# Mixed expert tiles: quarter-tile hidden layer computed row-major with column tiling, copied out by ScalarE and transposed back

A Trainium2 kernel in raw Bass, reviewed for correctness before it was run.

## The reference

~~~python
import numpy as np
import jax
import jax.numpy as jnp
def _softmax(x, axis=-1):
    return jax.nn.softmax(x, axis=axis)
def _gelu(x):
    return jax.nn.gelu(x, approximate=True)
def _silu(x):
    return jax.nn.silu(x)
def _sigmoid(x):
    return jax.nn.sigmoid(x)
def _layernorm(x, axis=-1, eps=1e-05):
    m = jnp.mean(x, axis=axis, keepdims=True)
    v = jnp.var(x, axis=axis, keepdims=True)
    return (x - m) / jnp.sqrt(v + eps)
def _scatter_add(tgt, idx, src, axis=0):
    return tgt.at[idx].add(src)
def _segment_sum(src, seg, n):
    return jax.ops.segment_sum(src, seg, n)
kernel_name = 'mk_flamingo_gated_d1_seqx_r4_9af99c'
def setup_inputs(seed: int=0):
    np.random.seed(seed)
    _w = jnp.asarray
    def _rec_inputs():
        import jax
        import jax.numpy as jnp
        _rk = jax.random.key(seed)
        x = -0.0003929 + 0.9999 * jax.random.normal(jax.random.fold_in(_rk, 1), (8, 256, 256), jnp.float32)
        _lenS = 256 - jax.random.randint(jax.random.fold_in(_rk, 7), (8,), 0, max(1, 256 // 4) + 1, jnp.int32)
        _lenS2 = 120 - jax.random.randint(jax.random.fold_in(_rk, 8), (8,), 0, max(1, 120 // 4) + 1, jnp.int32)
        _ctx_1024P = jax.random.normal(jax.random.fold_in(_rk, 11), (8, 16, 256), jnp.float32)
        _ctx_1024c = jax.random.dirichlet(jax.random.fold_in(_rk, 511), 0.3 * jnp.ones((16,), jnp.float32), (8, 120))
        _ctx_1024t = jnp.einsum('bsk,bkd->bsd', _ctx_1024c, _ctx_1024P)
        _ctx_1024t = _ctx_1024t * jax.lax.rsqrt(jnp.mean(jnp.square(_ctx_1024t)) + 1e-12) * 0.953939
        ctx_1024 = 2.81802e-05 + 1.00001 * (_ctx_1024t + 0.3 * jax.random.normal(jax.random.fold_in(_rk, 611), (8, 120, 256), jnp.float32))
        _g = jax.random.normal(jax.random.fold_in(_rk, 9001), (2, 1), jnp.float32)
        _g = jnp.sign(_g) * jnp.maximum(jnp.abs(_g), 1.0) + (_g == 0) * 1.0
        g_xattn = _g[0]
        g_ffn = _g[1]
        return (x, ctx_1024, g_xattn, g_ffn)
    x, ctx_1024, g_xattn, g_ffn = _rec_inputs()
    def _L0_xattn_setup():
        import jax, jax.numpy as jnp
        import numpy as np
        QUERY_DIM = 256
        HIDDEN_DIM = 256
        key = jax.random.key(seed)
        k1, k2, k3, k4 = jax.random.split(key, 4)
        query = jax.random.normal(k1, (8, 512, QUERY_DIM), dtype=jnp.float32)
        info = jax.random.normal(k2, (8, 512, HIDDEN_DIM), dtype=jnp.float32)
        bound = 1.0 / np.sqrt(QUERY_DIM)
        W = jax.random.uniform(k3, (HIDDEN_DIM, QUERY_DIM), jnp.float32, -bound, bound)
        b = jax.random.uniform(k4, (HIDDEN_DIM,), jnp.float32, -bound, bound)
        return {'query': query, 'info': info, 'W': W, 'b': b}
    _L0_xattn_all = _L0_xattn_setup()
    _L0_xattn_in = {k: v for k, v in _L0_xattn_all.items() if k in ('W', 'b')}
    del _L0_xattn_all
    def _L0_ffn_setup():
        import jax, jax.numpy as jnp
        import numpy as np
        N_HEADS = 4
        key = jax.random.key(seed)
        k1, k2, k3, k4 = jax.random.split(key, 4)
        dmodel, n_experts, expert_size = (256, 64, 128)
        B, S = (4, 512)
        x = jax.random.normal(k1, (B, S, dmodel), dtype=jnp.float32)
        expert_sel = jax.random.normal(k2, (n_experts, dmodel), dtype=jnp.float32) * dmodel ** (-0.5)
        keys = jax.random.normal(k3, (n_experts, dmodel, expert_size), dtype=jnp.float32) * dmodel ** (-0.5)
        values = jax.random.normal(k4, (n_experts, expert_size, dmodel), dtype=jnp.float32) * (n_experts * expert_size) ** (-0.5)
        return {'x': x, 'expert_sel': expert_sel, 'keys': keys, 'values': values}
    _L0_ffn_all = _L0_ffn_setup()
    _L0_ffn_in = {k: v for k, v in _L0_ffn_all.items() if k in ('expert_sel', 'keys', 'values')}
    del _L0_ffn_all
    return {'x': x, 'ctx_1024': ctx_1024, 'g_xattn': g_xattn, 'g_ffn': g_ffn, 'L0_xattn_W': _L0_xattn_in['W'], 'L0_xattn_b': _L0_xattn_in['b'], 'L0_ffn_expert_sel': _L0_ffn_in['expert_sel'], 'L0_ffn_keys': _L0_ffn_in['keys'], 'L0_ffn_values': _L0_ffn_in['values']}
def reference(x, ctx_1024, g_xattn, g_ffn, L0_xattn_W, L0_xattn_b, L0_ffn_expert_sel, L0_ffn_keys, L0_ffn_values):
    import jax
    import jax.numpy as jnp
    def _L0_xattn_ref(query, info, W, b):
        import jax, jax.numpy as jnp
        import numpy as np
        QUERY_DIM = 256
        HIDDEN_DIM = 256
        q = jnp.einsum('bsq,hq->bsh', query, W) + b
        scores = jax.nn.softmax(jnp.einsum('bsh,bmh->bsm', q, info), axis=-1)
        return jnp.einsum('bsm,bmh->bsh', scores, info)
    def _L0_ffn_ref(x, expert_sel, keys, values):
        import jax, jax.numpy as jnp
        import numpy as np
        N_HEADS = 4
        B, S, d = x.shape
        n_experts = keys.shape[0]
        xf = x.reshape(-1, d)
        N = xf.shape[0]
        logits = xf @ expert_sel.T
        sel = jax.nn.sigmoid(logits)
        sel_val, sel_idx = jax.lax.top_k(sel, N_HEADS)
        gates = jnp.zeros((N, n_experts), dtype=x.dtype)
        gates = gates.at[jnp.arange(N)[:, None], sel_idx].set(sel_val)
        h = jnp.einsum('nd,kde->nke', xf, keys)
        scores = jax.nn.relu(h) * gates[:, :, None]
        out = jnp.einsum('nke,kev->nv', scores, values)
        return out.reshape(B, S, -1)
    x = x + jnp.tanh(g_xattn[0]) * _L0_xattn_ref(_layernorm(x, axis=-1), ctx_1024, L0_xattn_W, L0_xattn_b)
    x = x + jnp.tanh(g_ffn[0]) * _L0_ffn_ref(_layernorm(x, axis=-1), L0_ffn_expert_sel, L0_ffn_keys, L0_ffn_values)
    return x
_drawn_inputs = setup_inputs
def setup_inputs(seed=0):
    import zlib
    import numpy as np
    out = dict(_drawn_inputs(seed))
    spreads = {}
    factors = {}
    for name, (base, spread) in spreads.items():
        noise = np.random.default_rng([zlib.crc32(name.encode()), seed]).standard_normal(out[name].shape)
        drawn = base * np.exp(spread * noise) if base else spread * noise
        out[name] = jnp.asarray(drawn.astype(out[name].dtype))
    for name, factor in factors.items():
        out[name] = (out[name] * factor).astype(out[name].dtype)
    return out
~~~

## The kernel before

This version passed the check below.

Parts that the change does not touch are left out, as marked.

~~~python
from contextlib import ExitStack
import concourse.bass as bass
from concourse import mybir
from concourse.bass import ds
F32 = mybir.dt.float32
BF16 = mybir.dt.bfloat16
I32 = mybir.dt.int32
U32 = mybir.dt.uint32
ALU = mybir.AluOpType
ACT = mybir.ActivationFunctionType
AX = mybir.AxisListType
P = 128
EPS = 1e-5
TABLES = "natural_log_exp_and_others"
class At:
    def __init__(self, offset, register=None, step=0):
        self.offset, self.register, self.step = offset, register, step
    def __add__(self, n):
        return At(self.offset + n, self.register, self.step)
    def __sub__(self, n):
        return self + -n
    @property
    def value(self):
        return self.offset if self.register is None else self.register * self.step + self.offset
    def div(self, n):
        return At(self.offset // n, self.register, self.step // n)
    def mod(self, n):
        return self.offset % n
def after(engine, semaphore, count, each=1):
    if not isinstance(count, At):
        count = At(count)
    if count.register is None and count.offset <= 0:
        return
    engine.wait_ge(semaphore, count.value * each)
def flamingo_block(nc, x, ctx, g_xattn, g_ffn, w_q, b_q, expert_sel, keys, values, out):
    B, S, D = x.shape
    M = ctx.shape[1]
    E = expert_sel.shape[0]
    F = keys.shape[2]
    K = 4
    N = B * S
    C = D // P
    T = N // P
    TB = S // P
    MS = M + E
    OS = D + E
    W = D + 1
    Q = 4
    H = P // Q
    PITCH = P + N
    NOWHERE = float(1 << 20)
    FR = 2
    FE = 16
    RB = 5
    R = 10
    ALONE = 40
    MIXED = "eeqeeqeeeqeeqeeqe" * 2
    GROUPS = 2
    TILES = ALONE + len(MIXED)
    QUADS = MIXED.count("q")
    GE, GQ = (MIXED.count(kind) // GROUPS for kind in "eq")
    V = 2
    REST = 25
    RING = 3
    PAIRS = R // 2
    UNITS = N * K // H - Q * Q
    SPARE = Q * (QUADS + REST * V)
    PAIR = 2 * M
    PT = 2 * TB
    ADDED = (1, 3, 6, 8, 10, 13)
    LATE = 24
    FREE_KEYS, FREE_VALUES = 56, (50, 61)
    LATE_LOADS = 5
    assert (D, M <= P, F, C, TB, E, N * K) == (2 * P, True, P, 2, 2, 64, 8192)
    assert R == PAIRS * V and TILES % 2 == 0 and REST % PAIRS == 0 and Q * (QUADS + REST * V) >= UNITS
    assert ALONE + MIXED.count("e") == E and E - LATE >= ALONE and ALONE % R == 0 and MIXED[:2] == "ee"
    assert MIXED == MIXED[:len(MIXED) // GROUPS] * GROUPS
    x_batches = x.rearrange("b (p s) d -> p b (s d)", p=P)
    out_tiles = out.rearrange("b (p s) d -> p b s d", p=P)
    x_slots = nc.dram_tensor("x_slots", [E * PITCH, W], F32).ap()
    slot_blocks = x_slots.rearrange("(e b r) w -> e b (r w)", e=E, r=FR)
    y_rows = nc.dram_tensor("y_rows", [N * K, D], F32).ap()
    y_tiles = y_rows.rearrange("(t p k) d -> p t (k d)", p=P, k=K)
    with ExitStack() as stack:
        def sb(name, shape, dt=F32):
            return stack.enter_context(nc.sbuf_tensor(name, shape, dt))
        def sem(name):
            return stack.enter_context(nc.semaphore(name))
        bank = stack.enter_context(nc.psum_tensor("bank", [P, 8, 512], F32))
# ... lines 90 to 98 left out
        padding = late_values[:, LATE * D - FR * W:LATE * D]
        assert C * B * MS + B * M <= (FREE_KEYS - E + LATE) * C * F and B * OS <= (FREE_VALUES[0] - E + LATE) * D
        assert (FREE_VALUES[1] - E + LATE) * D <= LATE * D - FR * W
        shared = sb("shared", [P, 2048])
        wq_sb = shared[:, 0:C * D].rearrange("p (c d) -> p c d", c=C)
        ctxT = shared[:, 512:512 + C * PAIR].rearrange("p (c m) -> p c m", c=C)
        statT = shared[0:2, 1024:1024 + 8 * P].rearrange("p (t n) -> p t n", t=8)
        hidT = shared[:, 0:2 * RING * P].rearrange("p (u n) -> p u n", u=2 * RING)
        routing = sb("routing", [P, Q * C * F])
        keys_now = [shared[:, 2 * RING * P:2 * RING * P + Q * C * F].rearrange("p (a f) -> p a f", a=Q),
                    routing[:].rearrange("p (a f) -> p a f", a=Q)]
        values_now = sb("values_now", [P, 2, Q, D])
# ... lines 111 to 122 left out
        gate_neg = sb("gate_neg", [P, 1])
        ident = sb("ident", [P, P])
        eps_col = sb("eps_col", [P, 1])
        ones_bf = sb("ones_bf", [P, P], BF16)
# ... lines 127 to 135 left out
        stats1 = sb("stats1", [P, T, 6])
        mv1 = sb("mv1", [P, T, 2])
        ln1 = sb("ln1", [P, T])
        rstd1 = sb("rstd1", [P, T])
        xT = sb("xT", [P, 2 * RING, D])
        top_dot = sb("top_dot", [P, T])
        neg_max = sb("neg_max", [P, T])
        probs = sb("probs", [P, 2, M])
        row_sum = sb("row_sum", [P, T])
        inv_sum = sb("inv_sum", [P, T])
        probsT = sb("probsT", [M, 2, P])
        stats2 = sb("stats2", [P, T, 6])
        mv2 = sb("mv2", [P, T, 2])
        ln2 = sb("ln2", [P, T])
        rstd2 = sb("rstd2", [P, T])
        top = sb("top", [P, T, 8])
        top_at = sb("top_at", [P, 2, 8], U32)
        chosen = sb("chosen", [P, 4, K, E], BF16)
        picked = routing[:, 0:2 * K * E].rearrange("p (t k e) -> p t k e", t=2, k=K)
        own_dot, logit, odds, score = (
            routing[:, (K + n) * 2 * E:(K + n + 1) * 2 * E].rearrange("p (t e) -> p t e", t=2) for n in range(4))
        pos_i = sb("pos_i", [P, T * K], I32)
        on_diag = sb("on_diag", [E, E])
        end_at = sb("end_at", [E, 1])
        count_i = sb("count_i", [E, 2], I32)
        units_f = sb("units_f", [E, 1])
        units_bf = sb("units_bf", [E, 1], BF16)
        unit_end = sb("unit_end", [E, 1])
        unit_start = sb("unit_start", [E, 1])
        lead = sb("lead", [E, 1])
        done = sb("done", [E, UNITS])
        unit_of = sb("unit_of", [E, UNITS])
        row_f = sb("row_f", [1, UNITS])
        alone_rows = sb("alone_rows", [1, ALONE], I32)
        mixed_rows = sb("mixed_rows", [1, GROUPS, GE + Q * GQ], I32)
        expert_of = sb("expert_of", [1, SPARE], I32)
        rest_rows = sb("rest_rows", [1, SPARE - Q * QUADS], I32)
        used_i = sb("used_i", [1, 2], I32)
        turns_i = sb("turns_i", [1, 1], I32)
        xg = rows[:, 0:R, :]
        y_sb = rows[:, R:2 * R, 0:D]
        xgT = xT
        yg = keys_sb[:].rearrange("p (t a) f -> p t (a f)", t=T)
        diag = values_sb[:].rearrange("p e d -> p (e d)")[:, 0:(len(ADDED) + 1) * K * P].rearrange(
            "p (t k n) -> p t k n", t=len(ADDED) + 1, k=K)
        pX, pPT, pO, rank_ps = bank[:, 0, 0:D], bank[0:M, 5, 0:P], bank[:, 6, 0:OS], bank[:, 4, 0:E]
        pS, pStat = bank[:, 2, 0:MS], bank[0:2, 3, 0:PT * P]
        ctx_ps = bank[:, 7, 0:C * PAIR]
        pBias, pCS = bank[0:2, 1, 0:PAIR], bank[0:M, 1, 256:256 + 2 * E]
        pSel, pBq = bank[:, 1, 256:256 + C * E], bank[:, 1, 0:C]
        def pT(i): return bank[:, i, :]
        def pH(i): return bank[:, (3, 6, 7)[i], 0:2 * P]
        def pY(i): return bank[:, 4 + i, :]
        def pSum(i): return bank[:, 6 + i, 0:D]
        end_ps, total_ps = bank[0:E, 5, 2 * UNITS:2 * UNITS + 1], bank[0:1, 5, 2 * UNITS + 4:2 * UNITS + 5]
        lead_ps, expert_ps = (bank[0:1, 5, n * UNITS:(n + 1) * UNITS] for n in (0, 1))
        ctx_in = [sem(f"ctx_in{i}") for i in range(B // 2)]
        x_in = [sem(f"x_in{i}") for i in range(B)]
        wq_in, bq_in, sel_in, g_in, weights_in = (sem(f"{n}_in") for n in ("wq", "bq", "sel", "g", "weights"))
        ident_ok, ident_zero, ones_ok, consts_ok, g_exp, g_own, tanh_ok = (
            sem(n) for n in ("ident_ok", "ident_zero", "ones_ok", "consts_ok", "g_exp", "g_own", "tanh_ok"))
        sel_own, sel_ok, sel_T, selT_ok, bq_T, wsum_ok, bq_ok = (
            sem(n) for n in ("sel_own", "sel_ok", "sel_T", "selT_ok", "bq_T", "wsum_ok", "bq_ok"))
        c_T, c_Tc, c_M, c_Mc, c_B, c_Bc, c_S, c_Sc = (
            sem(f"c_{n}") for n in ("T", "Tc", "M", "Mc", "B", "Bc", "S", "Sc"))
        a_stats, a_var, a_ln, a_std, a_rstd, a_st, a_stc = (
            sem(f"a_{n}") for n in ("stats", "var", "ln", "std", "rstd", "st", "stc"))
        a_T, a_Tc, a_S, a_dot, a_max, a_exp, a_PT, a_PTc, a_inv, a_O, a_x2 = (
            sem(f"a_{n}") for n in ("T", "Tc", "S", "dot", "max", "exp", "PT", "PTc", "inv", "O", "x2"))
        b_own, b_u, b_stats, b_var, b_ln, b_rstd, b_odds, b_score, b_top, b_at, b_hot = (
            sem(f"b_{n}") for n in ("own", "u", "stats", "var", "ln", "rstd", "odds", "score", "top", "at", "hot"))
        p_R, p_picked, p_pos, p_row, p_rows = (sem(f"p_{n}") for n in ("R", "picked", "pos", "row", "rows"))
        scattered = [sem(f"scattered{i}") for i in range(RB)]
        padding_ok, padded, late_in = sem("padding_ok"), sem("padded"), sem("late_in")
        r_count, r_own, r_first, r_units, r_end, r_unit, r_block, r_table, gates_ok = (
            sem(n) for n in ("r_count", "r_own", "r_first", "r_units", "r_end", "r_unit", "r_block", "r_table",
                             "gates_ok"))
        xg_in = [sem(f"xg_in{i}") for i in range(PAIRS)]
        e_T, e_Tc, e_H, e_h, e_Y, e_y, e_at, e_keys, e_values = (
            sem(f"e_{n}") for n in ("T", "Tc", "H", "h", "Y", "y", "at", "keys", "values"))
        y_out = [sem(f"y_out{i}") for i in range(PAIRS)]
        yg_in = [sem(f"yg_in{i}") for i in range(4)]
        experts_done, diag_ok, y_sum, y_added, y_mixed, out_done = (
            sem(n) for n in ("experts_done", "diag_ok", "y_sum", "y_added", "y_mixed", "out_done"))
        CONSTS = 11
        TABLE = 4
        block = stack.enter_context(nc.Block())
        def live(t):
            return 0 <= t < T
        own_tiles = [t for t in range(T) if t not in ADDED]
        in_pairs = [(t, u) for t, u in zip(own_tiles[0:-2:2], own_tiles[1:-2:2])]
        mixed_at = {t: 2 * K * (n + 1) for n, pair in enumerate(in_pairs) for t in pair}
        mixed_at |= {T - 2: 2 * K * (len(in_pairs) + 1), T - 1: 2 * K * (len(in_pairs) + 1) + K}
        units = [(0, 1), (1, 2)] + [(b, b + 2) for b in range(2, B, 2)]
        groups = [(0, 2), (2, 4)] + [(t, t + PT) for t in range(PT, T, PT)]
        def unit_of_batch(b):
            return next(n for n, (first, last) in enumerate(units) if first <= b < last)
        def group_of_tile(t):
            return next(n for n, (first, last) in enumerate(groups) if first <= t < last)
        CONTEXT_T = {1: 1, 4: 2, 8: 3}
        CONTEXT_M = {0: 1, 2: 2, 5: 3, 9: 4}
        CONTEXT_BS = {1: 1, 3: 2, 6: 3, 10: 4}
        STAT_T = {1: 1, 3: 2, 6: 3, 10: 4}
        def ahead(t):
            return 0 <= t < 2
        def placed_in(s):
            return [t for t in (s - 3, s - 2) if live(t) and ahead(t) == (t == s - 2)]
        def kind_of(t):
            return "e" if t < ALONE else MIXED[t - ALONE] if t < TILES else "q"
        def expert_at(t):
            return sum(kind_of(s) == "e" for s in range(t))
        def quad_at(t):
            return sum(kind_of(s) == "q" for s in range(t))
        quad_tiles = [t for t in range(TILES) if kind_of(t) == "q"]
        def slots_in(p):
            def landed(pair):
                return sum(16 if kind_of(t) == "e" else 16 * Q for t in (2 * pair, 2 * pair + 1))
            return At(sum(landed(n) for n in range(p.mod(PAIRS), p.offset + 1, PAIRS)), p.register, 2 * 16 * Q)
        def rows_by(p):
            return min(2 * p + 1, p + 2, TILES // 2 - 1) + 1
        def hidden_by(p):
            return min(p + 1, TILES // 2 - 1) + 1
        def begun(by, p):
            return range(by(p - 1) if p else 0, by(p))
        def rest_used(eng):
            eng.wait_ge(r_table, TABLE)
            return nc.values_load_multi_w_load_instructions(
                used_i[0:1, 1:2], engines=[eng.engine], min_val=0, max_val=REST * V,
                skip_runtime_bounds_check_because="it follows from a sum over experts of ceil((count - P) / H)")[1][0]
        def block_experts(eng, quad, quads):
            experts = nc.values_load_multi_w_load_instructions(
                expert_of[0:1, ds((quad.value) * Q, Q * quads)], engines=[eng.engine], min_val=0, max_val=E - 1,
                skip_runtime_bounds_check_because="they are sums over one expert's number at most")[1]
            return [experts[Q * n:Q * n + Q] for n in range(quads)]
        def rest_turns(eng, turn, used):
            with eng.If(used > 0):
                with eng.Fori(0, REST // PAIRS) as i:
                    for n in range(PAIRS):
                        with eng.If(used > i * R + n * V):
                            turn(At(TILES // 2 + n, i, PAIRS), At(QUADS + n * V, i, R))
        @block.sync
        def _(sp):
            def context_in(n):
# ... lines 279 to 318 left out
            def turn_alone(first):
                at_rows = rows_at(alone_rows[0:1, first:first + R], R)
                for u in range(R):
                    if u % 2 == 0:
                        buffer_free(At((first + u) // 2))
                    load_last(first + u, at_rows[u])
            def group_mixed(n):
# ... lines 326 to 328 left out
                for t in range(ALONE + n * each, ALONE + (n + 1) * each):
                    if t % 2 == 0:
                        buffer_free(At(t // 2))
                    if kind_of(t) == "e":
                        load_last(t, at_rows[e])
                        e += 1
                    else:
                        load_blocks(t, at_rows[q:q + Q])
                        q += Q
# ... lines 338 to 354 left out
            used = rest_used(sp)
            def turn(p, quad):
                at_rows = rows_at(rest_rows[0:1, ds(((quad - QUADS).value) * Q, Q * V)], Q * V)
                buffer_free(p)
                for u in range(V):
# ... lines 360 to 375 left out
        def _(pool):
            pool.memset(ident[:], 0.0).then_inc(ident_zero, 1)
            pool.wait_ge(ident_zero, 1)
            pool.affine_select(out=ident[:], in_=ident[:], compare_op=ALU.not_equal, fill=1.0, base=0,
                               pattern=[[-1, P]], channel_multiplier=1).then_inc(ident_ok, 1)
            pool.memset(eps_col[:], EPS).then_inc(consts_ok, 1)
# ... lines 382 to 423 left out
        def _(pe):
# ... lines 425 to 444 left out
            def context_B(n):
# ... lines 446 to 448 left out
                after(pe, c_Sc, n)
                at, width = first % 2 * M, (last - first) * M
                for c in range(C):
                    mm = pe.matmul(pBias[:, 0:width], col_sb[:, c, :], ctxT[:, c, at:at + width],
                                   start=c == 0, stop=c == C - 1)
                mm.then_inc(c_B, 1)
            def context_S(n):
                first, last = units[n]
                pe.wait_ge(c_Tc, first // 2 + 1)
                for b in range(first, last):
                    at = b % 2 * M
                    for c in range(C):
                        mm = pe.matmul(pCS[:, (b - first) * E:(b - first + 1) * E], ctxT[:, c, at:at + M],
                                       m_sb[:, c, 0, M:MS], start=c == 0, stop=c == C - 1)
                mm.then_inc(c_S, 1)
            def x_T(t):
                pe.wait_ge(x_in[t // TB], 16)
                after(pe, a_Tc, t)
                for c in range(C):
                    mm = pe.transpose(pX[:, c * P:(c + 1) * P], xs[:, t, c * P:(c + 1) * P], ident[:])
                mm.then_inc(a_T, 1)
            def stat_T(n):
# ... lines 471 to 473 left out
                for t in range(first, last):
                    mm = pe.transpose(pStat[:, (t - first) * P:(t - first + 1) * P], mv1[:, t, :], ident[:])
                mm.then_inc(a_st, 1)
            def choices(t, mask):
                for k in range(K):
                    mm = pe.matmul(rank_ps, mask[:], chosen[:, t % 4, k, :], start=False, stop=False,
                                   skip_group_check=True)
                return mm
            pe.wait_ge(ident_ok, 1)
            for n in range(8):
                pe.matmul(bank[:, 6, 0:P], ident[:], ident[:], start=True, stop=True)
            context_T(0)
            pe.wait_ge(bq_in, 16)
            pe.transpose(pBq, bq_rows[:], ident[0:C, 0:C]).then_inc(bq_T, 1)
            pe.wait_ge(sel_ok, 1)
            pe.wait_ge(bq_ok, 1)
            for c in range(C):
                mm = pe.transpose(pSel[:, c * E:(c + 1) * E], sel_sb[:, c * P:(c + 1) * P], ident[0:E, 0:E])
            mm.then_inc(sel_T, 1)
            x_T(0)
# ... lines 494 to 501 left out
            def ranks(t):
                pe.wait_ge(b_hot, t + 1)
                after(pe, p_picked, t)
                if t == 0:
                    for n in range(2):
                        pe.matmul(rank_ps, ones_bf[0:1, :], region_bf[:, n, :], start=n == 0, stop=False,
                                  skip_group_check=True)
                else:
                    choices(t - 1, from_)
                choices(t, before).then_inc(p_R, 1)
# ... lines 512 to 533 left out
            for s in range(T + 3):
# ... lines 535 to 538 left out
                if live(t):
                    pe.wait_ge(a_exp, t + 1)
                    after(pe, a_PTc, t)
                    pe.transpose(pPT, probs[:, t % 2, :], ident[:]).then_inc(a_PT, 1)
                    if s == 1:
                        context_B(CONTEXT_BS[s])
# ... lines 545 to 547 left out
                for t in placed_in(s):
                    if not ahead(t):
                        ranks(t)
                if live(s):
                    scores(s)
                t = s - 1
                if live(t) and not ahead(t):
                    attended(t)
                if live(s + 1):
# ... lines 557 to 574 left out
            pe.wait_ge(weights_in, 16 * 2 * (E - LATE) // 8)
            def slots_T(p, ring):
                after(pe, xg_in[p.mod(PAIRS)], slots_in(p))
                for u in range(2):
                    for c in range(C):
                        mm = pe.transpose(pT(ring)[:, u * D + c * P:u * D + (c + 1) * P],
                                          xg[:, 2 * p.mod(PAIRS) + u, c * P:(c + 1) * P], ident[:])
                mm.then_inc(e_T, 1)
            def hidden(u, ring, expert):
                for c in range(C):
                    mm = pe.matmul(pH(ring)[:, u * P:(u + 1) * P], keys_sb[:, expert * C + c, :],
                                   xgT[:, 2 * ring + u, c * P:(c + 1) * P], start=c == 0, stop=c == C - 1)
                return mm
            def hidden_quad(u, ring, quad):
                after(pe, e_keys, quad + 1, Q)
                for a in range(Q):
                    for c in range(C):
                        at = c * P + a * H
                        mm = pe.matmul(pH(ring)[:, u * P + a * H:u * P + (a + 1) * H],
                                       keys_now[quad.mod(2)][:, a, c * F:(c + 1) * F],
                                       xgT[:, 2 * ring + u, at:at + H], start=c == 0, stop=c == C - 1)
                return mm
            def result(u, ring, bank_of, expert):
                return pe.matmul(pY(bank_of)[:, u * D:(u + 1) * D], hidT[:, 2 * ring + u, :], values_sb[:, expert, :],
                                 start=True, stop=True)
            def result_quad(u, ring, bank_of, quad):
                after(pe, e_values, quad + 1, Q)
                for a in range(Q):
                    mm = pe.matmul(pY(bank_of)[a * H:(a + 1) * H, u * D:(u + 1) * D],
                                   hidT[:, 2 * ring + u, a * H:(a + 1) * H], values_now[:, quad.mod(2), a, :],
                                   start=True, stop=True, tile_position=(0, a * H))
                return mm
            pe.wait_ge(c_Mc, len(units))
            for n in range(8):
                pe.matmul(bank[:, 7, 0:D], ident[:], values_sb[:, 0, :], start=True, stop=True)
            pe.wait_ge(r_table, TABLE)
            for p in range(TILES // 2):
                for n in begun(rows_by, p):
                    slots_T(At(n), n % RING)
                for n in begun(hidden_by, p):
                    if n == ALONE // 2:
                        pe.wait_ge(late_in, 16 * LATE_LOADS)
                    pe.wait_ge(e_Tc, n + 1)
                    for u in range(2):
                        t = 2 * n + u
                        mm = (hidden(u, n % RING, expert_at(t)) if kind_of(t) == "e" else
                              hidden_quad(u, n % RING, At(quad_at(t))))
                    mm.then_inc(e_H, 1)
                pe.wait_ge(e_h, p + 1)
                after(pe, e_y, p - 1)
                for u in range(2):
                    t = 2 * p + u
                    mm = (result(u, p % RING, p % 2, expert_at(t)) if kind_of(t) == "e" else
                          result_quad(u, p % RING, p % 2, At(quad_at(t))))
                mm.then_inc(e_Y, 1)
            used = rest_used(pe)
            def turn(p, quad):
                slots_T(p, 0)
                after(pe, e_Tc, p + 1)
                for u in range(V):
                    mm = hidden_quad(u, 0, quad + u)
                mm.then_inc(e_H, 1)
                after(pe, e_h, p + 1)
                for u in range(V):
                    mm = result_quad(u, 0, 0, quad + u)
                mm.then_inc(e_Y, 1)
            rest_turns(pe, turn, used)
            pe.transpose(bank[0:M, 0, 0:P], ident[:, 0:M], ident[:]).then_inc(experts_done, 1)
            for n, t in enumerate(ADDED + (T - 1,)):
                at, end = (0, D) if t in ADDED else (D // 2, D)
                pe.wait_ge(diag_ok, n + 1)
                pe.wait_ge(yg_in[t % 4], 16 * (t // 4 + 1))
                after(pe, y_added, n - 1)
                pe.matmul(pSum(n % 2)[:, at:end], ident[:], xs[:, t, at:end], start=True, stop=False)
                for k in range(K):
                    mm = pe.matmul(pSum(n % 2)[:, at:end], diag[:, n, k, :], yg[:, t, k * D + at:k * D + end],
                                   start=False, stop=k == K - 1)
                mm.then_inc(y_sum, 1)
        @block.scalar
        def _(act):
# ... lines 655 to 659 left out
            def context_T(n):
                act.wait_ge(c_T, n + 1)
                after(act, c_B, n + 1 if n else 0)
                after(act, c_S, n + 1 if n else 0)
                act.copy(ctxT.rearrange("p c m -> p (c m)"), ctx_ps).then_inc(c_Tc, 1)
            def context_M(n):
                first, last = units[n]
                act.wait_ge(c_M, n + 1)
                act.copy(m_sb[:, :, first:last, 0:M],
                         ctx_ps.rearrange("p (c b m) -> p c b m", c=C, b=2)[:, :, first % 2:first % 2 + last - first, :]
                         ).then_inc(c_Mc, 1)
            def context_B(n):
                first, last = units[n]
                act.wait_ge(c_B, n + 1)
                after(act, c_S, n + 1 if n else 0)
                act.copy(bias_sb[:, first * M:last * M], pBias[:, 0:(last - first) * M]).then_inc(c_Bc, 1)
            def context_S(n):
                first, last = units[n]
                act.wait_ge(c_S, n + 1)
                act.copy(ctx_sb[:, first:last, D:OS],
                         pCS.rearrange("p (b e) -> p b e", b=2)[:, 0:last - first, :]).then_inc(c_Sc, 1)
            def deviation(n):
# ... lines 682 to 686 left out
            def stat_T(n):
                first, last = groups[n]
                act.wait_ge(a_st, n + 1)
                after(act, a_S, last - 2 * PT)
                at = first % (2 * PT)
                act.copy(statT[:, at:at + last - first, :].rearrange("p t n -> p (t n)"),
                         pStat[:, 0:(last - first) * P]).then_inc(a_stc, 1)
            def x_T(t):
                act.wait_ge(a_T, t + 1)
                after(act, a_S, t - 1)
                act.copy(xT[:, t % 2, :], pX).then_inc(a_Tc, 1)
            context_T(0)
            act.wait_ge(bq_T, 1)
            act.copy(col_sb[:, :, 1:2], pBq.rearrange("p (c a) -> p c a", a=1)).then_inc(bq_ok, 1)
            act.wait_ge(sel_T, 1)
            act.copy(m_sb[:, :, 0:2, M:MS],
                     pSel.rearrange("p (c a e) -> p c a e", c=C, a=1).broadcast_to([P, C, 2, E])).then_inc(selT_ok, 1)
            x_T(0)
# ... lines 705 to 720 left out
            def row_copies(t):
                n = t % RB * K
                act.wait_ge(p_row, t + 1)
                act.copy(rows[:, n:n + K, D:W],
                         result_row[:, t * K:(t + 1) * K].rearrange("p (k a) -> p k a", a=1)).then_inc(p_rows, 1)
                act.copy(rows[:, n + 1:n + K, 0:D],
                         rows[:, n:n + 1, 0:D].broadcast_to([P, K - 1, D])).then_inc(p_rows, 1)
            def deviation_behind(t):
# ... lines 729 to 732 left out
            for s in range(T + 3):
                t = s - 2
                if live(t):
                    if ahead(t):
                        row_copies(t)
                    else:
                        chances(t)
                if s - 1 in CONTEXT_BS:
# ... lines 741 to 754 left out
                t = s - 2
                if live(t) and not ahead(t):
                    row_copies(t)
                t = s
                if live(t):
# ... lines 760 to 763 left out
                    after(act, b_u, t - 1)
                    act.copy(own_dot[:, t % 2, :], pS[:, M:MS]).then_inc(b_own, 1)
                if live(s + 1):
                    x_T(s + 1)
                if s - 1 in CONTEXT_M:
                    context_M(CONTEXT_M[s - 1])
                if s - 1 in CONTEXT_T:
                    context_T(CONTEXT_T[s - 1])
                if s == 0:
                    deviation(1)
                if s in STAT_T and STAT_T[s] > 1:
                    deviation(STAT_T[s])
                t = s - 1
                if live(t) and not ahead(t):
                    deviation_behind(t)
            def rows_out(p, ring):
                after(act, e_T, p + 1)
                act.copy(xgT[:, 2 * ring:2 * ring + 2, :].rearrange("p u d -> p (u d)"), pT(ring)).then_inc(e_Tc, 1)
            def results_out(p, bank_of):
                after(act, e_Y, p + 1)
                after(act, y_out[p.mod(PAIRS)], p.div(PAIRS), 2 * 16)
                n = 2 * p.mod(PAIRS)
                act.copy(y_sb[:, n:n + 2, :], pY(bank_of).rearrange("p (u d) -> p u d", u=2)).then_inc(e_y, 1)
            for p in range(TILES // 2):
                for n in begun(rows_by, p):
                    rows_out(At(n), n % RING)
                results_out(At(p), p % 2)
            used = rest_used(act)
            def turn(p, quad):
                rows_out(p, 0)
                results_out(p, 0)
            rest_turns(act, turn, used)
            for b in range(B):
                for t in range(TB * b, TB * (b + 1)):
                    if t in ADDED:
                        act.wait_ge(y_sum, ADDED.index(t) + 1)
                        act.copy(xs[:, t, :], pSum(ADDED.index(t) % 2)).then_inc(y_added, 1)
                    if t == T - 1:
                        act.wait_ge(y_sum, len(ADDED) + 1)
                        act.copy(xs[:, t, D // 2:D], pSum(len(ADDED) % 2)[:, D // 2:D]).then_inc(y_added, 1)
                for part in ([slice(0, TB)] if b < B - 1 else [slice(0, 1), slice(1, TB)]):
                    tiles = range(TB * b + part.start, TB * b + part.stop)
                    for t in tiles:
                        if t in ADDED:
                            act.wait_ge(y_added, ADDED.index(t) + 1)
                        else:
                            act.wait_ge(y_mixed, mixed_at[t])
                        if t == T - 1:
# ... lines 812 to 814 left out
        def _(dve):
# ... lines 816 to 848 left out
            def picks(t):
                dve.wait_ge(p_R, t + 1)
                dve.tensor_tensor(picked[:, t % 2, :, :], chosen[:, t % 4, :, :],
                                  rank_ps.rearrange("p (a e) -> p a e", a=1).broadcast_to([P, K, E]),
                                  ALU.mult).then_inc(p_picked, 1)
# ... lines 854 to 887 left out
            def choose(t):
                dve.wait_ge(b_at, t + 1)
                after(dve, p_R, t - 2)
                dve.tensor_tensor(chosen[:, t % 4, :, :],
                                  iota_f[:, 0:E].rearrange("p (a e) -> p a e", a=1).broadcast_to([P, K, E]),
                                  top_at[:, t % 2, 0:K].rearrange("p (k a) -> p k a", a=1).broadcast_to([P, K, E]),
# ... lines 894 to 900 left out
            for s in range(T + 3):
# ... lines 902 to 911 left out
                t = s - 2
                if live(t) and not ahead(t):
                    row(t)
                for n in placed_in(s):
                    if not ahead(n):
                        picks(n)
                if live(t) and not ahead(t):
                    best(t)
                for n in placed_in(s):
                    if not ahead(n):
                        places(n)
                if live(s):
                    highest(s)
                if live(t) and not ahead(t):
                    best_at(t)
                    choose(t)
                if live(s - 1) and not ahead(s - 1):
                    behind_attention(s - 1)
                t = s - 1
# ... lines 931 to 979 left out
            own(dve.reciprocal(gate, top[:, :, 0:K]),
                dve.tensor_scalar(gate_neg[:], gate_tanh[:, 1:2], -1.0, None, ALU.mult))
            def relu(p, ring):
                after(dve, e_H, p + 1)
                dve.tensor_scalar(hidT[:, 2 * ring:2 * ring + 2, :].rearrange("p u n -> p (u n)"), pH(ring), 0.0, None,
                                  ALU.max).then_inc(e_h, 1)
            def keep_places(p):
                after(dve, xg_in[p.mod(PAIRS)], slots_in(p))
                n = 2 * p.mod(PAIRS)
                dve.tensor_copy(result_at[:, ds(p.value * 2, 2)].rearrange("p (u a) -> p u a", a=1),
                                xg[:, n:n + 2, D:W]).then_inc(e_at, 1)
            def keys_out(quad, experts):
                for a, expert in enumerate(experts):
                    dve.tensor_copy(keys_now[quad.mod(2)][:, a, :],
                                    keys_sb[:, ds(expert * C, C), :].rearrange("p c f -> p (c f)")).then_inc(e_keys, 1)
            def values_out(quad, experts):
                for a, expert in enumerate(experts):
                    dve.tensor_copy(values_now[:, quad.mod(2), a, :],
                                    values_sb[:, ds(expert, 1), :].rearrange("p a n -> p (a n)")).then_inc(e_values, 1)
            experts = []
            for p in range(TILES // 2):
# ... lines 1001 to 1011 left out
                for quad, t in enumerate(quad_tiles):
                    if t // 2 == p + 4:
                        keys_out(At(quad), experts[quad])
                    if t // 2 == p + 2:
                        if quad >= 2:
                            dve.wait_ge(e_Y, quad_tiles[quad - 2] // 2 + 1)
                        values_out(At(quad), experts[quad])
            used = rest_used(dve)
            def turn(p, quad):
                experts = block_experts(dve, quad, V)
                keep_places(p)
# ... lines 1023 to 1036 left out
            def combine(parts):
                n = mixed[0]
                for k in range(K):
                    for u, (t, at) in enumerate(parts):
                        after(dve, y_mixed, n + len(parts) * (k - 1) + u + 1)
                        dve.scalar_tensor_tensor(
                            out=xs[:, t, at], in0=yg[:, t, k * D + at.start:k * D + at.stop],
                            scalar=gate[:, t, k:k + 1], in1=xs[:, t, at], op0=ALU.mult, op1=ALU.add).then_inc(y_mixed, 1)
                mixed[0] = n + len(parts) * K
            mixed = [0]
# ... lines 1047 to 1054 left out
_INS = ["x", "ctx_1024", "g_xattn", "g_ffn", "L0_xattn_W", "L0_xattn_b", "L0_ffn_expert_sel",
        "L0_ffn_keys", "L0_ffn_values"]
def kernel(**inputs):
# ... lines 1058 to 1062 left out
    for name in _INS:
        a = np.ascontiguousarray(inputs[name])
        arrays[f"in_{name}"] = a
        args.append(nc.dram_tensor(f"in_{name}", a.shape, mybir.dt.from_np(a.dtype), kind="ExternalInput").ap())
    out = nc.dram_tensor("out", arrays["in_x"].shape, F32, kind="ExternalOutput").ap()
# ... lines 1068 to 1070 left out
~~~

## The change

For tiles that hold four 32-row blocks of different experts, the hidden layer is now computed with the gathered rows as the stationary operand and 128 key columns streaming. The four blocks occupy separate column tiles of the array and can run side by side. ScalarE copies the 128x128 result from the unused half of the hidden bank into `quad_out`, which reuses the finished `chosen` buffer, and TensorE transposes it into `pH` so that the ReLU and the second matmul stay as they were. The pair's ordinary expert matmul and the previous pair's results are placed between the two steps to hide the copy.

~~~diff
--- before.py
+++ after.py
@@ -150,8 +150,9 @@
         rstd2 = sb("rstd2", [P, T])
         top = sb("top", [P, T, 8])
         top_at = sb("top_at", [P, 2, 8], U32)
         chosen = sb("chosen", [P, 4, K, E], BF16)
+        quad_out = chosen[:].rearrange("p t k e -> p (t k e)").bitcast(F32).rearrange("p (n f) -> p n f", f=F)
         picked = routing[:, 0:2 * K * E].rearrange("p (t k e) -> p t k e", t=2, k=K)
         own_dot, logit, odds, score = (
             routing[:, (K + n) * 2 * E:(K + n + 1) * 2 * E].rearrange("p (t e) -> p t e", t=2) for n in range(4))
         pos_i = sb("pos_i", [P, T * K], I32)
@@ -185,8 +186,9 @@
         pSel, pBq = bank[:, 1, 256:256 + C * E], bank[:, 1, 0:C]
         def pT(i): return bank[:, i, :]
         def pH(i): return bank[:, (3, 6, 7)[i], 0:2 * P]
         def pY(i): return bank[:, 4 + i, :]
+        def pQ(i): return bank[:, (3, 6, 7)[i], 2 * P:2 * P + F]
         def pSum(i): return bank[:, 6 + i, 0:D]
         end_ps, total_ps = bank[0:E, 5, 2 * UNITS:2 * UNITS + 1], bank[0:1, 5, 2 * UNITS + 4:2 * UNITS + 5]
         lead_ps, expert_ps = (bank[0:1, 5, n * UNITS:(n + 1) * UNITS] for n in (0, 1))
         ctx_in = [sem(f"ctx_in{i}") for i in range(B // 2)]
@@ -209,8 +211,9 @@
         padding_ok, padded, late_in = sem("padding_ok"), sem("padded"), sem("late_in")
         r_count, r_own, r_first, r_units, r_end, r_unit, r_block, r_table, gates_ok = (
             sem(n) for n in ("r_count", "r_own", "r_first", "r_units", "r_end", "r_unit", "r_block", "r_table",
                              "gates_ok"))
+        e_Q, e_Qc = sem("e_Q"), sem("e_Qc")
         xg_in = [sem(f"xg_in{i}") for i in range(PAIRS)]
         e_T, e_Tc, e_H, e_h, e_Y, e_y, e_at, e_keys, e_values = (
             sem(f"e_{n}") for n in ("T", "Tc", "H", "h", "Y", "y", "at", "keys", "values"))
         y_out = [sem(f"y_out{i}") for i in range(PAIRS)]
@@ -246,8 +249,9 @@
             return sum(kind_of(s) == "e" for s in range(t))
         def quad_at(t):
             return sum(kind_of(s) == "q" for s in range(t))
         quad_tiles = [t for t in range(TILES) if kind_of(t) == "q"]
+        assert all(t // 2 < u // 2 for t, u in zip(quad_tiles, quad_tiles[1:]))
         def slots_in(p):
             def landed(pair):
                 return sum(16 if kind_of(t) == "e" else 16 * Q for t in (2 * pair, 2 * pair + 1))
             return At(sum(landed(n) for n in range(p.mod(PAIRS), p.offset + 1, PAIRS)), p.register, 2 * 16 * Q)
@@ -256,8 +260,10 @@
         def hidden_by(p):
             return min(p + 1, TILES // 2 - 1) + 1
         def begun(by, p):
             return range(by(p - 1) if p else 0, by(p))
+        def quads_of(p):
+            return [(u, 2 * p + u) for u in range(2) if kind_of(2 * p + u) == "q"]
         def rest_used(eng):
             eng.wait_ge(r_table, TABLE)
             return nc.values_load_multi_w_load_instructions(
                 used_i[0:1, 1:2], engines=[eng.engine], min_val=0, max_val=REST * V,
@@ -593,8 +599,20 @@
                         mm = pe.matmul(pH(ring)[:, u * P + a * H:u * P + (a + 1) * H],
                                        keys_now[quad.mod(2)][:, a, c * F:(c + 1) * F],
                                        xgT[:, 2 * ring + u, at:at + H], start=c == 0, stop=c == C - 1)
                 return mm
+            def quad_rows(u, ring, quad):
+                after(pe, e_keys, quad + 1, Q)
+                for c in range(C):
+                    for a in range(Q):
+                        at = c * P + a * H
+                        mm = pe.matmul(pQ(ring)[a * H:(a + 1) * H, :], xgT[:, 2 * ring + u, at:at + H],
+                                       keys_now[quad.mod(2)][:, a, c * F:(c + 1) * F], start=c == 0, stop=c == C - 1,
+                                       tile_position=(0, a * H))
+                mm.then_inc(e_Q, 1)
+            def quad_turned(u, ring, quad):
+                after(pe, e_Qc, quad + 1)
+                return pe.transpose(pH(ring)[:, u * P:(u + 1) * P], quad_out[:, quad.mod(2), :], ident[:])
             def result(u, ring, bank_of, expert):
                 return pe.matmul(pY(bank_of)[:, u * D:(u + 1) * D], hidT[:, 2 * ring + u, :], values_sb[:, expert, :],
                                  start=True, stop=True)
             def result_quad(u, ring, bank_of, quad):
@@ -614,20 +632,26 @@
                 for n in begun(hidden_by, p):
                     if n == ALONE // 2:
                         pe.wait_ge(late_in, 16 * LATE_LOADS)
                     pe.wait_ge(e_Tc, n + 1)
+                    for u, t in quads_of(n):
+                        quad_rows(u, n % RING, At(quad_at(t)))
                     for u in range(2):
                         t = 2 * n + u
-                        mm = (hidden(u, n % RING, expert_at(t)) if kind_of(t) == "e" else
-                              hidden_quad(u, n % RING, At(quad_at(t))))
-                    mm.then_inc(e_H, 1)
+                        if kind_of(t) == "e":
+                            mm = hidden(u, n % RING, expert_at(t))
+                    if not quads_of(n):
+                        mm.then_inc(e_H, 1)
                 pe.wait_ge(e_h, p + 1)
                 after(pe, e_y, p - 1)
                 for u in range(2):
                     t = 2 * p + u
                     mm = (result(u, p % RING, p % 2, expert_at(t)) if kind_of(t) == "e" else
                           result_quad(u, p % RING, p % 2, At(quad_at(t))))
                 mm.then_inc(e_Y, 1)
+                for n in begun(hidden_by, p):
+                    for u, t in quads_of(n):
+                        quad_turned(u, n % RING, At(quad_at(t))).then_inc(e_H, 1)
             used = rest_used(pe)
             def turn(p, quad):
                 slots_T(p, 0)
                 after(pe, e_Tc, p + 1)
@@ -778,16 +802,22 @@
                     deviation_behind(t)
             def rows_out(p, ring):
                 after(act, e_T, p + 1)
                 act.copy(xgT[:, 2 * ring:2 * ring + 2, :].rearrange("p u d -> p (u d)"), pT(ring)).then_inc(e_Tc, 1)
+            def quad_rows_out(quad, ring):
+                after(act, e_Q, quad + 1)
+                act.copy(quad_out[:, quad.mod(2), :], pQ(ring)).then_inc(e_Qc, 1)
             def results_out(p, bank_of):
                 after(act, e_Y, p + 1)
                 after(act, y_out[p.mod(PAIRS)], p.div(PAIRS), 2 * 16)
                 n = 2 * p.mod(PAIRS)
                 act.copy(y_sb[:, n:n + 2, :], pY(bank_of).rearrange("p (u d) -> p u d", u=2)).then_inc(e_y, 1)
             for p in range(TILES // 2):
                 for n in begun(rows_by, p):
                     rows_out(At(n), n % RING)
+                for n in begun(hidden_by, p):
+                    for u, t in quads_of(n):
+                        quad_rows_out(At(quad_at(t)), n % RING)
                 results_out(At(p), p % 2)
             used = rest_used(act)
             def turn(p, quad):
                 rows_out(p, 0)
~~~

## The check

The check is the build for the chip, then a run in the instruction-level simulator with its race detector on. The run must end, and the outputs must be finite and agree with the reference within bounds. The ways it can end:

A. it passes
B. a data race: two accesses to the same memory (SBUF, PSUM or DRAM) that nothing orders, a PSUM bank conflict among them
C. a semaphore race: a wait that different increments can meet, or an increment or clear that is not ordered with a wait and can change what the wait sees
D. deadlock or hang: instructions wait on each other for ever, whether the build finds the cycle, the simulator stops, or the run times out
E. NaN or inf turns up in an output or on the way
F. wrong values: finite, but they differ from the reference by more than the check allows
G. a read of memory that was never written or still holds another tile's data, or an access out of bounds
H. the build refuses the kernel: no space, an operand or instruction that the hardware rules do not allow, or a check of the builder such as low-precision accumulation
I. the chip stops the program with an error

## The review, before the run

**Schedule.** Quad tiles are 42, 45, 49, 52, 55, 59, 62, 66, 69, 72. Their pairs are 21, 22, 24, 26, 27, 29, 31, 33, 34, 36, strictly rising, so the new assert holds. Every such pair also holds one `e` tile.

**Semaphore counts.** `e_H` rises once per pair: at `hidden` when there is no quad, otherwise at the single `quad_turned`. `e_Q` and `e_Qc` rise once per quad, each from one engine, and are awaited at `quad + 1`. The rest turns still use `hidden_quad` and one `e_H` each. Safe.

**Deadlock.** In trip p TensorE does `slots_T(p+2)`, `quad_rows(p+1)`, `result(p)`, then waits for `e_Qc`. ScalarE does `rows_out(p+2)`, `quad_rows_out(p+1)`, `results_out(p)`. The orders agree. `relu(p+1)` needs an `e_H` that comes after `result(p)`, which needs `relu(p)`. No cycle found.

**`quad_out`.** 4·4·64 bf16 is 2048 bytes, or four 128-wide fp32 rows, of which two are used. `chosen` was last read in the routing phase, before `r_table`. Reuse is safe: `quad_rows(q)` follows `quad_turned(q-1)` in TensorE order, and ScalarE waits for its `e_Q`.

**`keys_now`.** `e_H` for a quad pair still follows the last read of the keys, so it covers at least what it did before. The middle of the VectorE loop is not shown.

**Accumulation.** `quad_rows` runs c outside and a inside, so four groups are open in one bank. They lie in four different 32-partition quadrants, and the PSUM page of the Trainium skill gives the clearing region as bank by quadrant, so partial sums survive. A stricter group check is a small risk. `hidden` later starts a group in the same bank, but that clears bits, not the finished `pQ` data.

**Shapes.** `pQ` is columns 256:384, clear of `pH` at 0:256. `tile_position=(0, a * H)` matches the output partitions, as in `result_quad`. The transpose of the result is new; the numerics are the same fp32 sums.

**Bank sharing, the least trusted place.** `pQ(i)` and `pH(i)` both lie in bank `(3, 6, 7)[i]`. Take pair 21 (ring 0, bank 3), in trip p = 20:
- `quad_rows(0, 0, ...)` writes bank 3, columns 256:384, and its last matmul raises `e_Q`.
- With no wait between, TensorE issues `hidden(1, 0, ...)` for tile 43. It writes bank 3, columns 128:256, on all 128 partitions.
- ScalarE has only `after(act, e_Q, quad + 1)` and then runs `act.copy(quad_out[...], pQ(ring))`, a read of bank 3 on all 128 partitions.

`e_Q` does not cover the `hidden` matmuls issued after it, and TensorE waits for `e_Qc` only later, in `quad_turned`. Nothing orders the ScalarE read against the TensorE write. The bytes are disjoint, but the PSUM page says two engines in one bank and quadrant collide even at disjoint columns. All ten quad pairs have this pattern.

The older code takes care here. `pe.wait_ge(bq_ok, 1)` separates `pSel` from the read of `pBq` in bank 1, and `context_B` on ScalarE waits for `c_S` before it reads `pBias`. Both guard disjoint columns of one bank. The new path has no such wait. Issuing `hidden` before `quad_rows`, or giving `pQ` a bank of its own, would close it.

The next user of the bank, pair n+3, is safe: an earlier trip waited for `e_h` of n, which follows `e_Qc`.

Chances: A 0.11, B 0.75, C 0.01, D 0.02, E 0.01, F 0.03, G 0.01, H 0.05, I 0.01.

Forecast: B

## The result

The version failed with a data race.

~~~text
PsumBankConflict: PSUM bank conflict (core 0): Activation READ(bank) and the earlier PE WRITE(bank) both use PSUM bank 3, partitions 0-31, and nothing orders them: the earlier instruction is PE instruction #569 and engine Activation is only synchronized with PE instructions through #567. Two engines may not access one 2048-byte PSUM bank within the same 32-partition quadrant at the same time, reads included and whether or not their bytes overlap (here partitions 0-127 on PE and 0-127 on Activation): the bank is one single-ported RAM per partition and the hardware does not arbitrate. On trn2 the NEFF runs to completion and NRT reports TRAINIUM_NC_ERROR_TYPE_PSUM_COLLISION (NRT_EXEC_COMPLETED_WITH_ERR, code 1004), a colliding read can return corrupted data and a colliding Activation or DVE write is mostly dropped; measured for every pairing of a PE write, an Activation read or write and a DVE read or write in one block, clean across quadrants and across banks. Order the two with a semaphore wait, or put them on different banks. (neuron-cc's scheduler fences such pairs, in a pass concourse does not run; Tile serializes the accesses to each PSUM bank.)
Prior Instruction I-2786 :  PE Matmult out=[dt.float32@bank_set+1664:[[4096, 128], [1, 128]]] in=[dt.float32@xT_set+384:[[1536, 128], [1, 128]], dt.float32@keys_sb_set+10880:[[16384, 128], [1, 128]]] start_tensor_calc=False stop_tensor_calc=True tile_size=(128, 128) tile_position=(0, 0) 
Current Instruction I-4078 : ACT TensorCopy wait:S[e_Q]>=1 out=[dt.float32@chosen_set:[[512, 128], [1, 128]]] in=[dt.float32@bank_set+1792:[[4096, 128], [1, 128]]]  update:S[e_Qc]++1
~~~

## The repair

A later version passed the same check. Against the failing version:

~~~diff
--- before.py
+++ after.py
@@ -181,19 +181,19 @@
             "p (t k n) -> p t k n", t=len(ADDED) + 1, k=K)
         pX, pPT, pO, rank_ps = bank[:, 0, 0:D], bank[0:M, 5, 0:P], bank[:, 6, 0:OS], bank[:, 4, 0:E]
         pS, pStat = bank[:, 2, 0:MS], bank[0:2, 3, 0:PT * P]
         ctx_ps = bank[:, 7, 0:C * PAIR]
         pBias, pCS = bank[0:2, 1, 0:PAIR], bank[0:M, 1, 256:256 + 2 * E]
         pSel, pBq = bank[:, 1, 256:256 + C * E], bank[:, 1, 0:C]
         def pT(i): return bank[:, i, :]
         def pH(i): return bank[:, (3, 6, 7)[i], 0:2 * P]
         def pY(i): return bank[:, 4 + i, :]
-        def pQ(i): return bank[:, (3, 6, 7)[i], 2 * P:2 * P + F]
+        def pQ(i): return bank[:, (6, 7, 3)[i], 2 * P:2 * P + F]
         def pSum(i): return bank[:, 6 + i, 0:D]
         end_ps, total_ps = bank[0:E, 5, 2 * UNITS:2 * UNITS + 1], bank[0:1, 5, 2 * UNITS + 4:2 * UNITS + 5]
         lead_ps, expert_ps = (bank[0:1, 5, n * UNITS:(n + 1) * UNITS] for n in (0, 1))
         ctx_in = [sem(f"ctx_in{i}") for i in range(B // 2)]
         x_in = [sem(f"x_in{i}") for i in range(B)]
         wq_in, bq_in, sel_in, g_in, weights_in = (sem(f"{n}_in") for n in ("wq", "bq", "sel", "g", "weights"))
         ident_ok, ident_zero, ones_ok, consts_ok, g_exp, g_own, tanh_ok = (
             sem(n) for n in ("ident_ok", "ident_zero", "ones_ok", "consts_ok", "g_exp", "g_own", "tanh_ok"))
         sel_own, sel_ok, sel_T, selT_ok, bq_T, wsum_ok, bq_ok = (
~~~

## Why

**The fault.** The new `pQ(i)` is `bank[:, (3, 6, 7)[i], 2 * P:2 * P + F]`, in the same bank as `pH(i)`. TensorE issues, for a pair n with a quad tile:

- `quad_rows(u, n % RING, ...)`, whose last matmul carries `mm.then_inc(e_Q, 1)`;
- then `mm = hidden(u, n % RING, expert_at(t))` for the pair's other tile, with no wait in between.

ScalarE waits only with `after(act, e_Q, quad + 1)` and then reads `pQ(ring)`. `e_Q` covers nothing issued after `quad_rows`. TensorE's wait on `e_Qc` stands later, in `quad_turned`. The `hidden` write and the ScalarE read are therefore unordered.

**The message, decoded.**
- The read is at `bank_set+1792` = 3·512 + 256, the start of `pQ(0)`. It waits `S[e_Q]>=1` and writes `chosen_set` at offset 0, so it is quad 0: tile 42, pair 21, ring 0.
- The write is at `bank_set+1664` = 3·512 + 128, the half of `pH(0)` for u = 1.
- Its `xT_set+384` is 1·256 + 128: slot `2 * ring + u` = 1, c = 1.
- Its `keys_sb_set+10880` is 85·128, and 85 = 42·2 + 1. So it is expert 42, c = 1, and `expert_at(43)` is 42.

The write is thus the second matmul of `hidden` for tile 43. Both instructions belong to n = 21, handled in trip p = 20 on both engines, since `hidden_by(20)` is 22. "Only synchronized with PE instructions through #567" against "#569" fits: the last `quad_rows` matmul, then the two of `hidden`. The columns are disjoint, but bank and partitions are shared.

**The repair.** One line changes: `pQ(i)` moves to `(6, 7, 3)[i]`, the bank that `pH` uses for pair n+1. No wait is added, and none is needed:

- Between `e_Q` of pair n and the `e_Qc` wait, TensorE writes only `pH` of pair n, which is now another bank, and `pY` in bank 4 or 5.
- Before `quad_rows` of pair n in trip n−1, the borrowed bank last held `pH` of pair n−2. The ReLU that read it is finished, because trip n−2 ran `pe.wait_ge(e_h, p + 1)`.
- A ReLU of pair n−1 still in flight reads the third bank of the ring.
- `hidden` of pair n+1 writes the borrowed bank in trip n, after `quad_turned` of pair n has waited for `e_Qc`.

This cures the fault: the concurrent accesses are on different banks, and the next writer is ordered behind the read. The repaired version passed the check. The other lines printed in the repair are unchanged context. All ten quad pairs had the same pattern, since each holds one `e` tile, and the one line covers them all.

**Not settled.** The numbering of TensorE instructions is not printed, so assigning #567 to the last `quad_rows` matmul is inferred. Issuing `hidden` before `quad_rows` in the shared bank would also put its writes under `e_Q`; that is not run.

## On a chip

Harm on a chip is likely whenever the two accesses overlap in time: the PSUM page of the Trainium skill reports that a TensorE write and a ScalarE read in one bank and quadrant raise `PSUM_COLLISION`, disjoint columns included, with the run ending in status 1004 and the read mostly returning wrong data. Here that could put wrong values into `quad_out` and so into the hidden layer of the mixed tiles. Whether the two overlap on a given chip run is not shown.

## The review in hindsight

The forecast was right, and so was the mechanism. The deciding step was to ask what `e_Q` covers: "`e_Q` does not cover the `hidden` matmuls issued after it, and TensorE waits for `e_Qc` only later, in `quad_turned`." Applying the collision rule by bank and quadrant, not by bytes, then settled it. The worked example, tile 43 writing bank 3 columns 128:256 against a read of columns 256:384, is the pair the tool reported.

One suggested remedy was loose. "Giving `pQ` a bank of its own" is not available in this phase: `pT` holds banks 0 to 2, `pH` holds 3, 6 and 7, and `pY` holds 4 and 5, which is all eight. The repair borrows the next pair's `pH` bank instead, and that needs the ordering through `e_h` and `e_Qc` to be checked.

The comparison with older code was also slightly too broad. In ScalarE's `context_B` the wait is `after(act, c_S, n + 1 if n else 0)`, so it does nothing for n = 0.

## What to carry to other kernels

When a change puts a new result into the unused columns of a PSUM bank, list every TensorE write to that bank issued between the producer's increment and the wait for the reader's increment. Unless another wait orders the two, any such write is unordered with the read, and where both touch a common 32-partition quadrant, disjoint columns do not excuse it. A bank lent by a neighbouring pipeline stage can serve in place of a new wait; check at least that its last reader is already waited for, that no other engine touches it while it is borrowed, and that its next writer comes after the wait for the borrowed read.
